# A change to a kernel

A Trainium2 kernel in Tile. Each change is traced through the code before it is run; then its result is given, and at the end why.

## The inputs

From the reference program:

~~~python
kernel_name = 'mk_gps_d1_gnn_r8_e2eb9b'
~~~

The reference program's inputs, by name, type and shape:

~~~text
x: float32 [6250, 256]
src: int32 [106250]
dst: int32 [106250]
edge_attr_64: float32 [106250, 64]
L0_gnn_u: float32 [64, 128]
L0_gnn_W1: float32 [448, 512]
L0_gnn_b1: float32 [512]
L0_gnn_W2: float32 [512, 256]
L0_gnn_b2: float32 [256]
L0_mix_Wq: float32 [4, 256, 256]
L0_mix_Wk: float32 [4, 256, 256]
L0_mix_Wv: float32 [4, 256, 256]
L0_mix_Wo: float32 [4, 256, 256]
L0_mix_bo: float32 [4, 256]
L0_mix_ln1_g: float32 [4, 256]
L0_mix_ln1_b: float32 [4, 256]
L0_mix_W1: float32 [4, 256, 1024]
L0_mix_b1: float32 [4, 1024]
L0_mix_W2: float32 [4, 1024, 256]
L0_mix_b2: float32 [4, 256]
L0_mix_ln2_g: float32 [4, 256]
L0_mix_ln2_b: float32 [4, 256]
L0_ffn_router_w: float32 [32, 256]
L0_ffn_router_b: float32 [32]
L0_ffn_W1: float32 [32, 256, 64]
L0_ffn_b1: float32 [32, 64]
L0_ffn_W2: float32 [32, 64, 256]
L0_ffn_b2: float32 [32, 256]
~~~

## The kernel

This version passes the check below. Parts that the changes do not touch are left out, as marked.

~~~python
from contextlib import ExitStack
import numpy as np
import concourse.bass as bass
import concourse.tile as tile
from concourse import mybir
from concourse._compat import with_exitstack
from concourse.masks import make_identity
F32 = mybir.dt.float32
I32 = mybir.dt.int32
I16 = mybir.dt.int16
BF16 = mybir.dt.bfloat16
U32 = mybir.dt.uint32
AF = mybir.ActivationFunctionType
ALU = mybir.AluOpType
AX = mybir.AxisListType
PSUM = bass.MemoryType.PSUM
DRAM = bass.MemoryType.DRAM
P = 128
N = 6250
D = 256
E = 106250
DE = 64
NT = (N + P - 1) // P
NG = (N + 511) // 512
HEADS, DH = 8, 32
DEPTH = 4
FF = 1024
NHB = FF // P
GH = 512
NX = 32
XH = 64
EPS = 1e-5
QK_SCALE = DH ** -0.25
ET = (E + P - 1) // P
EB = 4
NEB = (ET + EB - 1) // EB
CB = 1
NTAB = 4
TROWS = 6400
TDUMP = NT * P
# ... lines 41 to 48 stand in the diff
C_F1 = 32
C_GB = 64
C_U = 68
NCOL = 69
@with_exitstack
def graph_layer_kernel(ctx, tc, x, src, srct, edge, cols, rows, rwt, gw1, gw2, wq, wk, wv, wo, w1, w2, xw, out):
    nc = tc.nc
    ctx.enter_context(tc.manual_schedule())
    dram = ctx.enter_context(tc.tile_pool(name="dram", bufs=1, space=DRAM))
    const = ctx.enter_context(tc.tile_pool(name="const", bufs=1))
    psum = ctx.enter_context(tc.tile_pool(name="psum", bufs=6, space=PSUM))
    def bank(dtype=F32):
        return psum.tile([P, 512], dtype, name="mm")
    def bank2():
        return psum.tile([P, 2, 512], F32, name="seg", bufs=2)
    ident = const.tile([P, P], F32, name="ident")
    make_identity(nc, ident)
    eps = const.tile([P, 1], F32, name="eps")
    nc.vector.memset(eps, EPS)
    col = const.tile([P, NCOL], F32, name="col")
    lanes = const.tile([P, P], F32, name="lanes")
    nc.gpsimd.iota(lanes, pattern=[[1, P]], base=0, channel_multiplier=0, allow_small_or_imprecise_dtypes=True)
    first = const.tile([P, NX], F32, name="first")
    nc.gpsimd.iota(first, pattern=[[XCAP, NX]], base=0, channel_multiplier=0, allow_small_or_imprecise_dtypes=True)
    free = const.tile([P, NX], F32, name="free")
    spare = const.tile([1, 1], F32, name="spare")
    idle = const.tile([P, P], BF16, name="idle")
    nc.vector.memset(idle, 0.0)
    tabs = [dram.tile([TROWS, DE + 1], F32, name=f"tab{i}") for i in range(NTAB)]
    near = dram.tile([P, ET], I16, name="near")
    xtab = dram.tile([NX * XCAP, XROW], F32, name="xtab")
    def keep_warm(times):
        ps = bank()
        for _ in range(times):
            nc.tensor.matmul(ps, idle, idle[:, :1].to_broadcast([P, 512]), start=True, stop=True)
    keep_warm(28)
    def group(g):
        i0 = 4 * g
        n = min(4, NT - i0)
        r = min(P, N - i0 * P)
        return i0, n, r, i0 * P, min(512, N - i0 * P)
    def pairs(n):
        return [(j, min(2, n - j)) for j in range(0, n, 2)]
    def row_bcast(pool, i0, n, name):
        t = pool.tile([P, n], F32, name=name)
        nc.sync.dma_start(out=t, in_=rows[:, i0:i0 + n].to_broadcast([P, n]))
# ... lines 95 to 97 left out
    def layernorm(small, n, r, source, dest, keep=None):
        st = small.tile([P, 4, 6], F32, name="st")
# ... lines 100 to 102 left out
        for j in range(n):
            nc.vector.bn_stats(out=st[:r, j, :], in_=source(j))
            nc.vector.bn_aggr(out=mv[:r, j, :], in_=st[:r, j, :])
# ... lines 106 to 110 left out
        for j in range(n):
            nc.vector.tensor_scalar(out=dest(j), in0=source(j), scalar1=mv[:r, j, 0:1], scalar2=rs[:r, j:j + 1],
                                    op0=ALU.subtract, op1=ALU.mult)
# ... lines 114 to 125 left out
    qT = qp.tile([P, 2, N], F32, name="qT")
    M = qp.tile([P, 2, D], F32, name="M")
    with ExitStack() as body:
        small = body.enter_context(tc.tile_pool(name="small", bufs=3))
        state = body.enter_context(tc.tile_pool(name="state", bufs=1))
        wff = body.enter_context(tc.tile_pool(name="wff", bufs=1))
        ffp = body.enter_context(tc.tile_pool(name="ffp", bufs=1))
        X = state.tile([P, NT, D], F32, name="X")
# ... lines 134 to 147 left out
        def attn_out(l, g):
            i0, n, r, t0, cnt = group(g)
            for j0, m in pairs(n):
# ... lines 151 to 155 left out
                xs = X[:r, i0 + j0:i0 + j0 + m, :]
                nc.vector.tensor_tensor(out=xs, in0=ps[:r, :m, :], in1=xs, op=ALU.add)
                nc.vector.tensor_tensor(out=xs, in0=xs, in1=BO[l][:r].unsqueeze(1).to_broadcast([r, m, D]), op=ALU.add)
        def attn_out_first(l):
            i0, n, r, t0, cnt = group(0)
            xs = [X[:r, i0 + j0:i0 + j0 + m, :] for j0, m in pairs(n)]
            for x2 in xs:
                nc.vector.tensor_tensor(out=x2, in0=x2, in1=BO[l][:r].unsqueeze(1).to_broadcast([r, 2, D]), op=ALU.add)
            st = small.tile([P, 4, 6], F32, name="st")
# ... lines 165 to 167 left out
            for (j0, m), x2 in zip(pairs(n), xs):
# ... lines 169 to 174 left out
                for j in range(j0, j0 + m):
                    nc.vector.bn_stats(out=st[:r, j, :], in_=X[:r, i0 + j, :])
                    nc.vector.bn_aggr(out=mv[:r, j, :], in_=st[:r, j, :])
# ... lines 178 to 180 left out
            for j in range(n):
                nc.vector.tensor_scalar(out=Z2[0][j][:r], in0=X[:r, i0 + j, :], scalar1=mv[:r, j, 0:1], scalar2=rs[:r, j:j + 1],
                                        op0=ALU.subtract, op1=ALU.mult)
        def norm2(g):
            i0, n, r, t0, cnt = group(g)
            z = [ffp.tile([P, D], F32, name="z2", bufs=4) for _ in range(n)]
            layernorm(small, n, r, lambda j: X[:r, i0 + j, :], lambda j: z[j][:r])
            Z2[g] = z
        def attn_out_t(l, g):
            i0, n, r, t0, cnt = group(g)
# ... lines 191 to 193 left out
        def ff_in(l, g, middle=None):
            i0, n, r, t0, cnt = group(g)
# ... lines 196 to 198 left out
            for b0 in range(0, NHB, m):
# ... lines 200 to 202 left out
                part = [ps[:, i * P:i * P + cnt] if m > 1 else ps[:, :cnt] for i in range(m)]
                for i in range(m):
                    b = b0 + i
                    for k in range(2):
                        nc.tensor.matmul(part[i], w[:, k, b * P:(b + 1) * P], h[:, k, :cnt], start=(k == 0), stop=(k == 1))
                for i in range(m):
                    hid = ffp.tile([P, 512], F32, name="hid", bufs=NHB)
                    c = C_F1 + l * NHB + b0 + i
                    nc.scalar.activation(hid[:, :cnt], part[i], AF.Gelu, bias=col[:, c:c + 1], scale=1.0)
                    HID[g].append(hid)
        def ff_bias(l, g):
            i0, n, r, t0, cnt = group(g)
            xs = X[:r, i0:i0 + n, :]
            nc.vector.tensor_tensor(out=xs, in0=xs, in1=B2[l][:r].unsqueeze(1).to_broadcast([r, n, D]), op=ALU.add)
        def ff_out(l, g, bias=True, then=None):
            i0, n, r, t0, cnt = group(g)
            hid, w = HID.pop(g), FFW["w2", l]
            for j0, m in pairs(n):
# ... lines 221 to 225 left out
                xs = X[:r, i0 + j0:i0 + j0 + m, :]
                nc.vector.tensor_tensor(out=xs, in0=ps[:r, :m, :], in1=xs, op=ALU.add)
                if bias:
                    nc.vector.tensor_tensor(out=xs, in0=xs, in1=B2[l][:r].unsqueeze(1).to_broadcast([r, m, D]), op=ALU.add)
                if then is not None:
                    then(j0, m)
        with ExitStack() as mix:
            wqp = mix.enter_context(tc.tile_pool(name="wqp", bufs=1))
            ap = mix.enter_context(tc.tile_pool(name="ap", bufs=1))
            ep = mix.enter_context(tc.tile_pool(name="ep", bufs=2))
            WQ = {}
            def load_x(g):
                i0, n, r, t0, cnt = group(g)
                nc.sync.dma_start(out=X[:r, i0:i0 + n, :], in_=node_rows(x, i0, n, r))
# ... lines 240 to 250 left out
            def norms_a(g):
                i0, n, r, t0, cnt = group(g)
                st = small.tile([P, 4, 6], F32, name="st")
                mv = small.tile([P, 4, 2], F32, name="mv")
                sd = small.tile([P, 4], F32, name="sd")
                for j in range(n):
                    nc.vector.bn_stats(out=st[:r, j, :], in_=X[:r, i0 + j, :])
                    nc.vector.bn_aggr(out=mv[:r, j, :], in_=st[:r, j, :])
                nc.scalar.activation(sd[:r, :n], mv[:r, :n, 1], AF.Sqrt, bias=eps[:r], scale=1.0)
                LN[g] = mv, sd
            def norms_b(g):
                i0, n, r, t0, cnt = group(g)
# ... lines 263 to 266 left out
                nc.vector.tensor_tensor(out=v1[:r, :n], in0=mv[:r, :n, 1], in1=rs[:r, :n], op=ALU.mult)
                nc.vector.tensor_tensor(out=v1[:r, :n], in0=v1[:r, :n], in1=rs[:r, :n], op=ALU.mult)
                nc.scalar.activation(v1[:r, :n], v1[:r, :n], AF.Sqrt, bias=eps[:r], scale=1.0)
                for j in range(n):
                    nc.vector.tensor_scalar(out=X[:r, i0 + j, :], in0=X[:r, i0 + j, :], scalar1=mv[:r, j, 0:1],
                                            scalar2=rs[:r, j:j + 1], op0=ALU.subtract, op1=ALU.mult)
# ... lines 273 to 275 left out
                for j in range(n):
                    nc.scalar.activation(z[:r, j, :], X[:r, i0 + j, :], AF.Copy, scale=rs1[:r, j:j + 1])
# ... lines 278 to 281 left out
            nc.scalar.activation(wgt, expo, AF.Exp, scale=float(np.log(3.0)))
            norms_a(0)
            norms_b(0)
            srcf = ep.tile([P, ET], F32, name="srcf", bufs=1)
            nc.sync.dma_start(out=srcf.bitcast(I32), in_=src)
            for g in range(3, NG):
                load_x(g)
            nc.vector.tensor_copy(srcf, srcf.bitcast(I32))
            wide = qT[:, 1, N - ET:].bitcast(I32)
            half = qT[:, 1, N - 2 * ET:N - ET].bitcast(I16)[:, :ET]
            nc.sync.dma_start(out=wide, in_=srct.rearrange("o (p t) -> (o p) t", p=P))
            near_row = near.rearrange("(o p) t -> o (p t)", o=1)
            dumpi = ep.tile([P, 1], I32, name="dumpi", bufs=1)
# ... lines 295 to 297 left out
            nc.vector.tensor_scalar(out=twice, in0=wgt, scalar1=2.0, scalar2=None, op0=ALU.mult)
            ebuf = [ep.tile([P, CB * EB, DE + 2], F32, name=f"edge{i}", bufs=1) for i in range(4)]
            for t in ebuf:
                nc.vector.memset(t[:, :, DE:DE + 1], 1.0)
                nc.vector.tensor_copy(t[:, :, DE + 1:], wgt.unsqueeze(1).to_broadcast([P, CB * EB, 1]))
# ... lines 303 to 310 left out
            def clear(e):
                nc.sync.dma_start(out=xtab[e * XCAP:e * XCAP + XCLEAR, :].rearrange("(p r) c -> p r c", p=P),
                                  in_=zero[:, :XROW].unsqueeze(1).to_broadcast([P, XCLEAR // P, XROW]))
            EDGE, ALL, EQ, SUM, PART = {}, {}, {}, {}, {}
            steps = {"load": 0, "match": 0, "split": 0, "sum": 0, "add": 0}
            def edge_load():
# ... lines 317 to 324 left out
                nc.sync.dma_start(out=al[:, :m].rearrange("p m e -> p (m e)"),
                                  in_=near_row[:, t0 * P:(t0 + m) * P].to_broadcast([P, m * P]))
# ... lines 327 to 330 left out
            def edge_match():
# ... lines 332 to 338 left out
                nc.vector.tensor_tensor(out=eq[:, :m], in0=ALL.pop(b)[:, :m],
                                        in1=srcf[:, t0:t0 + m].unsqueeze(2).to_broadcast([P, m, P]), op=ALU.is_equal)
# ... lines 341 to 343 left out
            def edge_split():
# ... lines 345 to 350 left out
                rest = ep.tile([P, EB, DE], F32, name="rest", bufs=3)
                nc.vector.tensor_tensor(out=rest[:, :m], in0=e[:, :m, :DE], in1=upper(e[:, :m, :DE]), op=ALU.subtract)
                low = ep.tile([P, EB, DE], BF16, name="low", bufs=3)
                nc.vector.tensor_tensor(out=low[:, :m], in0=rest[:, :m], in1=upper(rest[:, :m]), op=ALU.subtract)
                PART[b] = upper(rest), low
# ... lines 356 to 371 left out
            def edge_add():
# ... lines 373 to 379 left out
                nc.vector.tensor_scalar(out=a[:, :m], in0=s[:, :m, DE + 1], scalar1=twice, scalar2=dump, op0=ALU.is_ge, op1=ALU.mult)
                row = ep.tile([P, EB], I32, name="row", bufs=4)
                nc.vector.tensor_tensor(out=row[:, :m], in0=srcf[:, t0:t0 + m], in1=a[:, :m], op=ALU.max)
                for i in range(m):
                    nc.gpsimd.indirect_dma_start(
                        out=tabs[i], out_offset=bass.IndirectOffsetOnAxis(ap=row[:, i:i + 1], axis=0),
                        in_=s[:, i, :DE + 1], in_offset=None, compute_op=ALU.add)
# ... lines 387 to 393 left out
            def edges(times=1):
                for _ in range(times):
                    edges_sum()
                    edges_match()
            HT1, EK, QS, KT = {}, {}, {}, {}
            ctxt = {}
            def norm1(g):
                i0, n, r, t0, cnt = group(g)
                z = ap.tile([P, 4, D], F32, name="z1", bufs=3)
                layernorm(small, n, r, lambda j: X[:r, i0 + j, :], lambda j: z[:r, j, :])
                Z1[g] = z
            def norm1_part(g, j0, m):
                i0, n, r, t0, cnt = group(g)
                if j0 == 0:
                    Z1[g] = ap.tile([P, 4, D], F32, name="z1", bufs=3)
                layernorm(small, m, r, lambda j: X[:r, i0 + j0 + j, :], lambda j: Z1[g][:r, j0 + j, :])
            def norm1_t(l, g):
                i0, n, r, t0, cnt = group(g)
                HT1[g] = ap.tile([P, 2, 512], F32, name="hT1") if g + 1 < NG else ffp.tile([P, 2, 512], F32, name="hT2")
                transposed(HT1[g], [Z1[g][:, j, :] for j in range(n)], n, r, cnt, C_G1 + 2 * l, C_B1 + 2 * l)
            def keys(l, g, then=None):
                i0, n, r, t0, cnt = group(g)
# ... lines 416 to 418 left out
                for b in range(2):
# ... lines 420 to 423 left out
                    nc.vector.tensor_reduce(out=gm[:, b:b + 1], in_=ps[:, :cnt], axis=AX.X, op=ALU.max)
# ... lines 425 to 436 left out
                nc.vector.tensor_scalar(out=nb, in0=mx, scalar1=-QK_SCALE, scalar2=None, op0=ALU.mult)
# ... lines 438 to 446 left out
                if g:
                    nc.vector.tensor_tensor(out=ctxt["l"], in0=ctxt["l"], in1=alpha, op=ALU.mult)
# ... lines 449 to 453 left out
            def queries(l, g, which):
                i0, n, r, t0, cnt = group(g)
# ... lines 456 to 463 left out
                if g + 1 < NG:
# ... lines 465 to 469 left out
                nc.vector.tensor_reduce(out=qm[:r, :mh], in_=qp, axis=AX.X, op=ALU.max)
                nc.vector.tensor_tensor(out=q[:r, :mh], in0=qp, in1=qm[:r, :mh].unsqueeze(2).to_broadcast([r, mh, DH]),
# ... lines 472 to 474 left out
            def queries_norm(g, which):
                q, mh = QS[g, which]
                r = group(g)[2]
                sm = small.tile([P, 2 * HEADS], F32, name="sm")
                nc.vector.tensor_reduce(out=sm[:r, :mh], in_=q[:r, :mh], axis=AX.X, op=ALU.add)
                nc.vector.reciprocal(sm[:r, :mh], sm[:r, :mh])
                nc.vector.tensor_tensor(out=q[:r, :mh], in0=q[:r, :mh],
                                        in1=sm[:r, :mh].unsqueeze(2).to_broadcast([r, mh, DH]), op=ALU.mult)
# ... lines 483 to 486 left out
            def keys_t(g):
                i0, n, r, t0, cnt = group(g)
# ... lines 489 to 498 left out
            def queries_t(g, blocks=(0, 1), between=None):
                i0, n, r, t0, cnt = group(g)
# ... lines 501 to 512 left out
            def context(g, blocks=(0, 1)):
                i0, n, r, t0, cnt = group(g)
# ... lines 515 to 523 left out
                else:
                    for b in blocks:
                        nc.vector.scalar_tensor_tensor(out=ctxt["C"][:, b], in0=ctxt["C"][:, b], scalar=alpha[:, b:b + 1],
                                                       in1=ps[:, b], op0=ALU.mult, op1=ALU.add)
# ... lines 528 to 531 left out
            def context_last(l, fill):
                g = NG - 1
                i0, n, r, t0, cnt = group(g)
# ... lines 535 to 538 left out
                for b in range(2):
                    nc.vector.tensor_scalar(out=C[:, b], in0=C[:, b], scalar1=alpha[:, b:b + 1], scalar2=rl[:, b:b + 1],
                                            op0=ALU.mult, op1=ALU.mult)
                ps = [bank()[:, :D] for _ in range(2)]
                for b in range(2):
                    nc.tensor.matmul(ps[b], kt[b][:r, :P], Z1[g][:r, 0, :], start=True, stop=True)
                    nc.vector.scalar_tensor_tensor(out=C[:, b], in0=ps[b], scalar=rl[:, b:b + 1], in1=C[:, b],
                                                   op0=ALU.mult, op1=ALU.add)
                GT = ap.tile([P, 512], F32, name="kt", bufs=2).rearrange("p (k c) -> p k c", k=2)
                gc, bc = C_G1 + 2 * l, C_B1 + 2 * l
                for b in range(2):
                    pt = [bank()[:, :P] for _ in range(2)]
                    for k in range(2):
                        nc.tensor.transpose(pt[k], C[:, b, k * P:(k + 1) * P], ident)
                    nc.scalar.activation(GT[:, 0, b * P:(b + 1) * P], pt[0], AF.Identity, bias=col[:, bc:bc + 1],
                                         scale=col[:, gc:gc + 1])
                    nc.vector.tensor_scalar(out=GT[:, 1, b * P:(b + 1) * P], in0=pt[1], scalar1=col[:, gc + 1:gc + 2],
                                            scalar2=col[:, bc + 1:bc + 2], op0=ALU.mult, op1=ALU.add)
                    if b == 0:
                        fill[0]()
                CT = ap.tile([P, 512], F32, name="ek", bufs=2)[:, :2 * P].rearrange("p (b c) -> p b c", b=2)
                for b in range(2):
                    pv = bank()[:, :P]
                    for k in range(2):
                        nc.tensor.matmul(pv, WQ[l][:, k, 2 * D + b * P:2 * D + (b + 1) * P], GT[:, k, b * P:(b + 1) * P],
                                         start=(k == 0), stop=(k == 1))
                    nc.vector.tensor_tensor(out=CT[:, b], in0=pv, in1=heads, op=ALU.mult)
                for b in range(2):
                    ps = bank()
                    nc.tensor.matmul(ps[:, :D], CT[:, b], FFW["wo", l][:, b, :], start=True, stop=True)
                    nc.scalar.copy(M[:, b], ps[:, :D])
                fill[1]()
            norm1_t(0, 0)
            norms_a(1)
            clear_tabs()
            load_wo(0)
            load_bo(0)
            load_w1(0)
            load_w2(0)
            for g in range(NG - 1):
                if g:
                    keys_t(g - 1)
# ... lines 581 to 587 stand in the diff
                        queries_t(g - 1)
                    queries(0, g, 0)
                    queries(0, g, 1)
                keys(0, g, then=rest)
                for i in range(2):
                    queries_norm(g, i)
                if g:
                    context(g - 1)
                if g == 1:
                    nc.vector.tensor_copy(half, wide)
# ... lines 598 to 611 stand in the diff
                g = NG - 2
                queries_t(g, (0,), between=lambda: keys_t(g + 1))
                context_last(l, (lambda: (queries_norm(g + 1, 0), queries_t(g, (1,))), lambda: queries_t(g + 1)))
            keys(0, NG - 1, then=lambda: queries(0, NG - 1, 0))
            context(NG - 2)
            last_steps(0)
            for l in range(DEPTH - 1):
                attn_out_first(l)
                load_wqkv(l + 1)
                attn_out(l, 1)
                attn_out_t(l, 0)
                edges()
                norm2(1)
                load_wo(l + 1)
                for g in range(NG - 1):
                    def middle():
                        if g == 1:
                            norm2(2)
                        edges()
                        ff_bias(l, g)
                    ff_in(l, g, middle=middle)
                    edges()
                    attn_out_t(l, g + 1)
                    if g:
                        context_t(g - 1)
                    if 0 < g < NG - 2:
                        attn_out(l, g + 2)
                        norm2(g + 2)
                    elif g:
                        load_bo(l + 1)
                    def then(j0, m):
                        norm1_part(g, j0, m)
                        if j0 == 0:
                            edges()
                    ff_out(l, g, bias=False, then=then)
                    if l * (NG - 1) + g < NX:
                        clear(l * (NG - 1) + g)
                    if g:
                        edges_match()
                        context(g - 1)
                    else:
                        attn_out(l, 2)
                        edges_match()
                    norm1_t(l + 1, g)
                    edges_sum()
                    if g + 2 < NG:
# ... lines 658 to 664 stand in the diff
                load_w1(n)
                ff_bias(l, g + 1)
                keys_t(g)
                queries(n, g, 0)
                queries(n, g, 1)
                queries_norm(g, 0)
                ff_out(l, g + 1, bias=False)
                load_w2(n)
                norm1(g + 1)
                queries_norm(g, 1)
                context(g, (0,))
                norm1_t(n, g + 1)
                context(g, (1,))
                keys(n, g + 1, then=lambda: queries(n, g + 1, 0))
                if n + 1 == DEPTH:
                    while steps["add"] < NEB:
                        edges()
                last_steps(n)
            l = DEPTH - 1
        with ExitStack() as gs:
            gw = gs.enter_context(tc.tile_pool(name="gw", bufs=1, reuse_waits="tile"))
            gp = gs.enter_context(tc.tile_pool(name="gp", bufs=1, reuse_waits="tile"))
            gwx = gw.tile([P, 2, GH], F32, name="gwx")
            gwe = gw.tile([P, GH], F32, name="gwe")
            gwu = gw.tile([P, GH], F32, name="gwu")
            gwo = gw.tile([P, GH // P, D], F32, name="gwo")
            gb2 = row_bcast(gw, 2 * DEPTH * D, D, "gb2")
            rb = row_bcast(gw, (2 * DEPTH + 1) * D, NX, "rb")
            rw = gw.tile([P, 2, NX], F32, name="rw")
# ... lines 694 to 700 left out
            before = gw.tile([P, P], BF16, name="before")
            nc.gpsimd.memset(before, 1.0)
            nc.gpsimd.affine_select(out=before, in_=before, compare_op=ALU.is_gt, fill=0.0, base=0,
# ... lines 704 to 706 left out
            nc.vector.tensor_copy(free, first)
            down = gw.tile([P, NX], F32, name="down")
            nc.vector.tensor_scalar(out=down, in0=lanes[:, :NX], scalar1=-1.0, scalar2=float(NX), op0=ALU.mult, op1=ALU.add)
            number = gw.tile([P, NT], I32, name="number")
            nc.gpsimd.iota(number, pattern=[[P, NT]], base=0, channel_multiplier=1)
            XT, ZX, AGG, GT, GHID, ROWS, OH = {}, {}, {}, {}, {}, {}, {}
            def graph_load(g):
                i0, n, r, t0, cnt = group(g)
# ... lines 715 to 726 left out
            def graph_in(g):
                i0, n, r, t0, cnt = group(g)
                xt, tb = XT[g]
                zx = [gp.tile([P, D], F32, name="zx", bufs=4) for _ in range(n)]
                layernorm(small, n, r, lambda j: xt[:r, j, :], lambda j: zx[j][:r])
                nc.vector.tensor_tensor(out=tb[:r, :n, 0:2], in0=tb[:r, :n, 0:2], in1=tb[:r, :n, 2:4], op=ALU.add)
                nc.vector.tensor_tensor(out=tb[:r, :n, 0], in0=tb[:r, :n, 0], in1=tb[:r, :n, 1], op=ALU.add)
                rc = small.tile([P, 4], F32, name="rc")
                nc.vector.tensor_scalar(out=rc[:r, :n], in0=tb[:r, :n, 0, DE], scalar1=1.0, scalar2=None, op0=ALU.max)
                nc.vector.reciprocal(rc[:r, :n], rc[:r, :n])
                ag = tb.rearrange("p j i c -> p j (i c)")
                for h in (1, 0):
                    nc.vector.tensor_tensor(out=ag[:r, :n, h * DE:(h + 1) * DE], in0=ag[:r, :n, :DE],
                                            in1=rc[:r, :n].unsqueeze(2).to_broadcast([r, n, DE]), op=ALU.mult)
                ZX[g], AGG[g] = zx, ag
            def graph_hidden_t(g):
                i0, n, r, t0, cnt = group(g)
                xT = gp.tile([P, 2, 512], F32, name="xT")
                transposed(xT, ZX.pop(g), n, r, cnt)
                ag = AGG.pop(g)
                ps = bank()
                for j in range(n):
                    nc.tensor.transpose(ps[:, j * P:j * P + r], ag[:r, j, :2 * DE], ident[:r, :r])
                aT = gp.tile([P, 512], F32, name="aT")
                nc.vector.tensor_copy(aT[:, :cnt], ps[:, :cnt])
                GT[g] = xT, aT
            def graph_hidden(g):
                i0, n, r, t0, cnt = group(g)
# ... lines 755 to 771 left out
            def graph_rest(g):
                i0, n, r, t0, cnt = group(g)
                xt, _ = XT.pop(g)
                xs = X[:r, i0:i0 + n, :]
                nc.vector.tensor_tensor(out=xs, in0=xs, in1=gb2[:r].unsqueeze(1).to_broadcast([r, n, D]), op=ALU.add)
                nc.vector.tensor_tensor(out=xs, in0=xs, in1=xt[:r, :n, :], op=ALU.add)
            def graph_rows(g, j0, m, ps):
                i0, n, r, t0, cnt = group(g)
                if j0 == 0:
                    rows = gp.tile([P, n, XROW], F32, name="rows" if n > 1 else "rows1")
                    ROWS[g] = rows, gp.tile([P, 4, D], F32, name="z3")
                    nc.vector.tensor_copy(rows[:r, :n, D].bitcast(I32), number[:r, i0:i0 + n])
                rows, z = ROWS[g]
                nc.vector.tensor_tensor(out=rows[:r, j0:j0 + m, :D], in0=ps[:r, :m, :], in1=X[:r, i0 + j0:i0 + j0 + m, :],
                                        op=ALU.add)
                layernorm(small, m, r, lambda j: rows[:r, j0 + j, :D], lambda j: z[:r, j0 + j, :],
                          keep=rows[:, j0:j0 + m, D + 1:])
            def graph_out(g, which=(0, 1)):
                i0, n, r, t0, cnt = group(g)
# ... lines 791 to 798 left out
            def per_expert(r, n, a):
                return a[:r].unsqueeze(1).to_broadcast([r, n, NX])
            def choose_t(g):
                i0, n, r, t0, cnt = group(g)
                rows, z = ROWS[g]
                GT["z", g] = zT = gp.tile([P, 2, 512], F32, name="zT")
                transposed(zT, [z[:, j, :] for j in range(n)], n, r, cnt)
            def choose(g):
                i0, n, r, t0, cnt = group(g)
# ... lines 808 to 812 left out
                def per_node(a):
                    return a[:r, :n].unsqueeze(2).to_broadcast([r, n, NX])
# ... lines 815 to 817 left out
                nc.vector.tensor_reduce(out=best[:r, :n], in_=lg[:r, :n], axis=AX.X, op=ALU.max)
                nc.vector.tensor_tensor(out=lg[:r, :n], in0=lg[:r, :n], in1=per_node(best), op=ALU.is_equal)
                nc.vector.tensor_tensor(out=lg[:r, :n], in0=lg[:r, :n], in1=per_expert(r, n, down), op=ALU.mult)
                nc.vector.tensor_reduce(out=best[:r, :n], in_=lg[:r, :n], axis=AX.X, op=ALU.max)
                oh = gp.tile([P, 4, NX], BF16, name="oh")
                nc.vector.tensor_tensor(out=oh[:r, :n], in0=per_expert(r, n, down), in1=per_node(best), op=ALU.is_equal)
                OH[g] = oh, lg, best
            def route(g):
                i0, n, r, t0, cnt = group(g)
                rows, z = ROWS.pop(g)
# ... lines 828 to 831 left out
                for j in range(n - 1):
                    nc.tensor.matmul(ps[:r, j + 1:], ones[:r, :r], oh[:r, j:j + 1].to_broadcast([r, n - 1 - j, NX]),
# ... lines 834 to 836 left out
                nc.vector.tensor_tensor(out=lg[:r, :n], in0=ps[:r], in1=per_expert(r, n, free), op=ALU.add)
                nc.vector.tensor_tensor(out=free, in0=tot, in1=free, op=ALU.add)
                nc.vector.tensor_tensor(out=lg[:r, :n], in0=lg[:r, :n], in1=oh[:r, :n], op=ALU.mult)
                nc.vector.tensor_reduce(out=best[:r, :n], in_=lg[:r, :n], axis=AX.X, op=ALU.add)
                to = small.tile([P, 4], I32, name="to")
                nc.vector.tensor_copy(to[:r, :n], best[:r, :n])
                for j in range(n):
                    st = nc.gpsimd.indirect_dma_start(
                        out=xtab, out_offset=bass.IndirectOffsetOnAxis(ap=to[:r, j:j + 1], axis=0),
                        in_=rows[:r, j, :], in_offset=None)
                    tc.declare_no_dep(st.ins, group="xtab", reason="rows of other nodes")
                    tc.add_to_no_dep_group("xtab", st.ins)
                    nc.gpsimd.memset(spare, 0.0)
# ... lines 850 to 857 left out
            graph_in(0)
            for g in range(NG - 1):
                ff_in(l, g)
                if g:
                    graph_in(g)
                attn_out_t(l, g + 1)
                if g:
                    graph_out(g - 1)
                graph_hidden_t(g)
                graph_load(g + 1)
                ff_out(l, g)
                graph_rest(g)
                if g:
                    choose_t(g - 1)
                else:
                    graph_bias()
                if g + 2 < NG:
                    attn_out(l, g + 2)
                    norm2(g + 2)
                if g:
                    choose(g - 1)
                if g + 3 == NG:
                    attn.close()
                    tw = ctx.enter_context(tc.tile_pool(name="tw", bufs=1, side="right", reuse_waits="tile"))
                    for e in range(NX // 2):
                        expert_weights(e)
                    hbuf = [tw.tile([P, 2 * P], F32, name=f"xh{i}") for i in range(2)]
                    for t in hbuf:
                        nc.gpsimd.memset(t[XH:, :], 0.0)
                        nc.gpsimd.memset(t[XH:XH + 1, :], 1.0)
                    mine2 = tw.tile([P, 4], F32, name="mine2")
                    nc.gpsimd.iota(mine2[:, :2], pattern=[[1, 2]], base=0, channel_multiplier=2, allow_small_or_imprecise_dtypes=True)
                    nc.gpsimd.iota(mine2[:, 2:3], pattern=[[0, 1]], base=0, channel_multiplier=1, allow_small_or_imprecise_dtypes=True)
                    tok = tw.tile([P, 2 * NX + MOST], I32, name="tok")
                    nc.gpsimd.iota(tok, pattern=[[0, 2 * NX + MOST]], base=N, channel_multiplier=0)
# ... lines 893 to 907 stand in the diff
            graph_rest(g)
            ps = bank().rearrange("p (j d) -> p j d", j=2)
            for b, h in enumerate(HID.pop(g)):
                nc.tensor.matmul(ps[:r, 0, :], h[:, :r], FFW["w2", l][:, b, :], start=(b == 0), stop=False)
            choose_t(g - 1)
            choose(g - 1)
            for b, h in enumerate(GHID[g]):
                nc.tensor.matmul(ps[:r, 0, :], h[:, :r], gwo[:, b, :], start=False, stop=(b == GH // P - 1))
            route(g - 1)
            graph_rows(g, 0, 1, ps)
            keep_warm(9)
            choose_t(g)
            keep_warm(1)
            choose(g)
            keep_warm(6)
            route(g)
            keep_warm(24)
    mp = ctx.enter_context(tc.tile_pool(name="mp", bufs=1, reuse_waits="tile"))
    ld = ctx.enter_context(tc.tile_pool(name="ld", bufs=3, reuse_waits="tile"))
    count = mp.tile([P, NX], F32, name="count")
    nc.vector.tensor_tensor(out=count, in0=free, in1=first, op=ALU.subtract)
    used = mp.tile([P, NX, 2], I32, name="used")
    for t in range(2):
        nc.vector.tensor_scalar(out=used[:, :, t], in0=count, scalar1=mine2[:, t:t + 1], scalar2=None, op0=ALU.is_gt)
    XG, Z, ZT, HX = {}, {}, {}, {}
# ... lines 933 to 938 stand in the diff
    nc.vector.tensor_scalar(out=more_i, in0=more_i, scalar1=7, scalar2=None, op0=ALU.arith_shift_right)
# ... lines 940 to 947 stand in the diff
    nc.vector.tensor_scalar(out=sel, in0=ends, scalar1=mine, scalar2=None, op0=ALU.is_le)
    nc.vector.tensor_reduce(out=which, in_=sel, axis=AX.X, op=ALU.add)
    nc.vector.tensor_scalar(out=which, in0=which, scalar1=float(NX - 1), scalar2=None, op0=ALU.min)
    nc.vector.tensor_scalar(out=sel, in0=lanes[:, :NX], scalar1=which, scalar2=None, op0=ALU.is_equal)
    skip = mp.tile([P, NX], F32, name="skip")
    nc.vector.tensor_tensor(out=skip, in0=ends, in1=more, op=ALU.subtract)
    at = mp.tile([P, 4], F32, name="at")
    nc.vector.tensor_tensor(out=skip, in0=skip, in1=sel, op=ALU.mult)
    nc.vector.tensor_reduce(out=at[:, 0:1], in_=skip, axis=AX.X, op=ALU.add)
    nc.vector.tensor_tensor(out=at[:, 0:1], in0=mine, in1=at[:, 0:1], op=ALU.subtract)
    nc.vector.tensor_scalar(out=at[:, 0:1], in0=at[:, 0:1], scalar1=2.0, scalar2=float(P), op0=ALU.add, op1=ALU.mult)
    nc.vector.tensor_tensor(out=sel, in0=sel, in1=count, op=ALU.mult)
    nc.vector.tensor_reduce(out=at[:, 2:3], in_=sel, axis=AX.X, op=ALU.add)
    nc.vector.tensor_tensor(out=at[:, 2:3], in0=at[:, 2:3], in1=at[:, 0:1], op=ALU.subtract)
    nc.vector.scalar_tensor_tensor(out=at[:, 1:2], in0=at[:, 2:3], scalar=0.0, in1=at[:, 0:1], op0=ALU.is_gt, op1=ALU.mult)
    of = mp.tile([P, 3], I32, name="of")
    nc.vector.tensor_copy(of[:, 0:1], which)
    nc.vector.scalar_tensor_tensor(out=of[:, 1:2], in0=which, scalar=float(XCAP), in1=at[:, 1:2], op0=ALU.mult, op1=ALU.add)
    nc.vector.tensor_copy(of[:, 2:3], ends[:, NX - 1:])
    used2 = mp.tile([P, MOST], I32, name="used2")
# ... lines 968 to 1006 stand in the diff
        nc.sync.dma_start(out=XW2[s], in_=xw[bass.ds(e, 1), :, :].rearrange("o p c -> (o p) c"))
    def other_load(s):
        t = ld.tile([P, XROW], F32, name="xg", bufs=SOME)
        a = nc.values_load(of[s:s + 1, 1:2], engines=[nc.sync.engine], min_val=0, max_val=NX * XCAP - P, skip_runtime_bounds_check_because="the table holds no other")
        nc.sync.dma_start(out=t, in_=xtab[bass.ds(a, P), :])
        XG["more", s] = t.unsqueeze(1)
    def parts(s):
        if isinstance(s, tuple):
            i = s[1]
            return 1, XW2[i], used2[:, i:i + 1], tok[:, 2 * NX + i:2 * NX + i + 1]
        return 2, XWT[s], used[:, s], tok[:, 2 * s:2 * s + 2]
    def expert_z(s):
# ... lines 1019 to 1024 stand in the diff
        nc.vector.copy_predicated(out=to, mask=mask, data=xg[:, :, D].bitcast(I32))
    def expert_t(s):
        n = parts(s)[0]
        z = Z.pop(s)
        ps = bank().rearrange("p (k c) -> p k c", k=2)
        for t in range(n):
            zv = z[:, t].rearrange("p (c k) -> p c k", k=2)
            for k in range(2):
                nc.tensor.transpose(ps[:, k, t * P:(t + 1) * P], zv[:, :, k], ident)
        ZT[s] = zT = ld.tile([P, 2, 2 * P], F32, name="zT")
        nc.scalar.copy(zT[:, :, :n * P], ps[:, :, :n * P])
    def expert_hidden(s, turn):
        n, w, mask, to = parts(s)
        zT = ZT.pop(s)
        ps = bank()
        for k in range(2):
            nc.tensor.matmul(ps[:XH, :n * P], w[:, k * XH:(k + 1) * XH], zT[:, k, :n * P], start=(k == 0), stop=(k == 1))
        h = hbuf[turn % 2]
        nc.scalar.activation(h[:XH, :n * P], ps[:XH, :n * P], AF.Relu, bias=w[:XH, XW - 1:], scale=1.0)
        HX[s] = h
    def expert_out(s):
        n, w, mask, to = parts(s)
        xg = XG.pop(s)
        h = HX.pop(s)
        ps = bank().rearrange("p (t d) -> p t d", t=2)
        for t in range(n):
            nc.tensor.matmul(ps[:, t], h[:, t * P:(t + 1) * P], w[:, 2 * XH:2 * XH + D], start=True, stop=True)
        o = ld.tile([P, 2, D], F32, name="o", bufs=8)
        nc.vector.scalar_tensor_tensor(out=o[:, :n], in0=ps[:, :n], scalar=0.0, in1=xg[:, :, :D], op0=ALU.max, op1=ALU.add)
        for t in range(n):
            st = nc.gpsimd.indirect_dma_start(out=out, out_offset=bass.IndirectOffsetOnAxis(ap=to[:, t:t + 1], axis=0),
# ... lines 1056 to 1061 stand in the diff
        expert_z(slots[0])
        for s in range(m + 2):
            if s + 1 < m:
                expert_z(slots[s + 1])
            if s < m:
                expert_t(slots[s])
            if 1 <= s < m + 1:
                expert_hidden(slots[s - 1], s - 1)
            if s >= 2:
                expert_out(slots[s - 2])
            if between is not None:
                between(s)
    def loads(s):
        if s == 0:
# ... lines 1076 to 1082 stand in the diff
    left = nc.values_load(of[0:1, 2:3], min_val=0, max_val=MOST)
    with tc.If(left > SOME):
        def ahead(s):
            i = SOME + 6 + s
            if i < MOST:
                other_weights(i)
                other_load(i)
        for i in range(SOME, SOME + 6):
            other_weights(i)
            other_load(i)
        experts([("more", i) for i in range(SOME, MOST)], ahead)
def _laid_out(i):
    src = np.concatenate([i["src"], np.full(P * ET - E, N, i["src"].dtype)]).reshape(P, ET)
    edge = i["edge_attr_64"]
    edge = np.concatenate([edge, np.zeros((P * ET - E, DE), edge.dtype)]).reshape(P, ET, DE)
    def cols(a):
        return np.asarray(a).reshape(-1, P).T
    col = np.concatenate([cols(i[f"L0_mix_{n}"]) for n in ("ln1_g", "ln1_b", "ln2_g", "ln2_b", "b1")]
                         + [cols(i["L0_gnn_b1"]), cols(i["L0_gnn_u"][0])], axis=1)
    row = np.concatenate([np.asarray(i[n]).reshape(-1)
                          for n in ("L0_mix_bo", "L0_mix_b2", "L0_gnn_b2", "L0_ffn_router_b")])[None]
    b1 = np.asarray(i["L0_ffn_b1"])
    xw2 = np.concatenate([i["L0_ffn_W2"], i["L0_ffn_b2"][:, None, :]], axis=1)
    xw2 = np.concatenate([xw2, np.concatenate([b1, np.zeros((NX, 1), b1.dtype)], axis=1)[:, :, None]], axis=2)
    xw2 = np.concatenate([xw2, np.zeros((NX, P - XH - 1, D + 1), b1.dtype)], axis=1)
    xw = np.concatenate([np.asarray(i["L0_ffn_W1"]).reshape(NX, P, 2 * XH), xw2], axis=2)
    return {
        "x": i["x"], "src": src, "srct": src.T.reshape(1, -1), "edge": edge, "cols": col, "rows": row, "rwt": np.asarray(i["L0_ffn_router_w"]).T,
        "gw1": i["L0_gnn_W1"], "gw2": i["L0_gnn_W2"], "wq": i["L0_mix_Wq"], "wk": i["L0_mix_Wk"], "wv": i["L0_mix_Wv"],
        "wo": i["L0_mix_Wo"], "w1": i["L0_mix_W1"], "w2": i["L0_mix_W2"], "xw": xw,
    }
def kernel(**inputs):
# ... lines 1115 to 1122 left out
    args.append(nc.dram_tensor("out_x", (N, D), F32, kind="ExternalOutput").ap())
# ... lines 1124 to 1127 left out
~~~

## The check

Each version is built for the chip and then run in the instruction-level simulator with its race detector on. The run must end, and the outputs must be finite and agree with the reference within bounds. A version can fail by a data race, a semaphore race, a deadlock, NaN or inf, wrong values, a read of memory that it has not written, or a refusal by the build. The simulator fills memory that was never written with NaN and refuses most reads of bytes that still belong to an earlier tile. Tile gives a tile its slot at its first write; tiles of one tag take their slots in the order in which the code first writes them, while other ready work may be reordered; a deadlock over slots is found when the kernel is built.

## Change 1, to the kernel above

~~~diff
--- before.py
+++ after.py
@@ -41,8 +41,7 @@
 SOME = 12
 MOST = N // P - 1
 XCAP = 50 * P
-XCLEAR = 8 * P
-NBIG = N // (XCLEAR + 1)
+XCLEAR = 2 * P
 XROW = D + 3
 XW = 2 * XH + D + 1
 C_G1, C_B1, C_G2, C_B2 = 0, 8, 16, 24
@@ -581,7 +580,7 @@
                 else:
                     keep_warm(6)
                 norms_b(g + 1)
-                if g + 2 < NG:
+                if g and g + 2 < NG:
                     norms_a(g + 2)
                 def rest():
                     if g:
@@ -598,14 +597,15 @@
                     nc.sync.dma_start(out=near, in_=half)
                     edge_load()
                     edge_load()
-                elif g == 3:
+                elif g == 5:
                     edge_match()
                     edge_split()
                     edge_load()
+                elif g == 7:
                     edge_match()
                     edge_split()
-                elif g > 3:
-                    edges()
+                if g == 0:
+                    norms_a(2)
                 norm1_t(0, g + 1)
             keys_t(NG - 2)
             def last_steps(l):
@@ -658,7 +658,7 @@
                         qk(l + 1, g)
                     else:
                         keys(l + 1, g)
-                    edges(2 - g % 2)
+                    edges(1 if g % 4 == 3 else 2)
                 g = NG - 2
                 n = l + 1
                 ff_in(l, g + 1)
@@ -893,15 +893,16 @@
                 elif g + 2 == NG:
                     for e in range(NX // 2, NX):
                         expert_weights(e)
+                if g + 2 == NG:
+                    graph_in(g + 1)
                 graph_hidden(g)
                 if g:
                     route(g - 1)
             g = NG - 1
             r = group(g)[2]
             ff_in(l, g)
-            graph_in(g)
+            graph_hidden_t(g)
             graph_out(g - 1, (0,))
-            graph_hidden_t(g)
             graph_hidden(g)
             graph_out(g - 1, (1,))
             ff_bias(l, g)
@@ -933,6 +934,8 @@
     for e in range(NX):
         XG[e] = mp.tile([P, 2, XROW], F32, name=f"xg{e}")
         nc.sync.dma_start(out=XG[e], in_=xtab[e * XCAP:e * XCAP + 2 * P, :].rearrange("(p t) c -> p t c", t=2))
+    one_row = mp.tile([P, NX], F32, name="one_row")
+    nc.vector.memset(one_row, 1.0)
     mine = mine2[:, 2:3]
     more_i = mp.tile([P, NX], I32, name="more_i")
     nc.vector.tensor_scalar(out=more_i, in0=count, scalar1=float(P - 1), scalar2=None, op0=ALU.add)
@@ -940,8 +943,6 @@
     more = mp.tile([P, NX], F32, name="more")
     nc.vector.tensor_scalar(out=more, in0=more_i, scalar1=-2.0, scalar2=0.0, op0=ALU.add, op1=ALU.max)
     ends = mp.tile([P, NX], F32, name="ends")
-    one_row = mp.tile([P, NX], F32, name="one_row")
-    nc.vector.memset(one_row, 1.0)
     nc.vector.tensor_tensor_scan(out=ends, data0=one_row, data1=more, initial=0.0, op0=ALU.mult, op1=ALU.add)
     which = mp.tile([P, 1], F32, name="which")
     sel = mp.tile([P, NX], F32, name="sel")
@@ -968,39 +969,9 @@
     ps = bank()
     nc.tensor.transpose(ps[:, :MOST], at[:MOST, 2:3].to_broadcast([MOST, P]), ident[:MOST, :MOST])
     nc.vector.tensor_scalar(out=used2, in0=ps[:, :MOST], scalar1=mine, scalar2=None, op0=ALU.is_gt)
+    bits = mp.tile([P, MOST], I32, name="bits")
+    nc.vector.tensor_scalar(out=bits, in0=used2, scalar1=-1.0, scalar2=None, op0=ALU.mult)
     keep_warm(20)
-    big = mp.tile([P, NX], F32, name="big")
-    nth = mp.tile([P, NX], F32, name="nth")
-    nc.vector.tensor_scalar(out=big, in0=count, scalar1=float(XCLEAR), scalar2=None, op0=ALU.is_gt)
-    nc.vector.tensor_tensor_scan(out=nth, data0=one_row, data1=big, initial=0.0, op0=ALU.mult, op1=ALU.add)
-    each = mp.tile([P, NBIG, NX], F32, name="each")
-    part = mp.tile([P, NBIG, NX], F32, name="part")
-    full = [P, NBIG, NX]
-    nc.vector.tensor_tensor(out=each, in0=nth.unsqueeze(1).to_broadcast(full),
-                            in1=lanes[:, 1:NBIG + 1].unsqueeze(2).to_broadcast(full), op=ALU.is_equal)
-    nc.vector.tensor_tensor(out=each, in0=each, in1=big.unsqueeze(1).to_broadcast(full), op=ALU.mult)
-    own = mp.tile([P, NBIG], F32, name="own")
-    row = mp.tile([P, NBIG], F32, name="row")
-    nc.vector.tensor_tensor(out=part, in0=each, in1=count.unsqueeze(1).to_broadcast(full), op=ALU.mult)
-    nc.vector.tensor_reduce(out=own, in_=part, axis=AX.X, op=ALU.add)
-    nc.vector.tensor_tensor(out=part, in0=each, in1=free.unsqueeze(1).to_broadcast(full), op=ALU.mult)
-    nc.vector.tensor_reduce(out=row, in_=part, axis=AX.X, op=ALU.add)
-    rest = mp.tile([P, NBIG], I32, name="rest")
-    nc.vector.tensor_scalar(out=rest, in0=own, scalar1=-1.0, scalar2=None, op0=ALU.mult)
-    nc.vector.tensor_scalar(out=rest, in0=rest, scalar1=P - 1, scalar2=None, op0=ALU.bitwise_and)
-    nc.vector.tensor_scalar(out=own, in0=rest, scalar1=mine, scalar2=float(1 << 21), op0=ALU.is_le, op1=ALU.mult)
-    nc.vector.tensor_tensor(out=row, in0=row, in1=own, op=ALU.add)
-    blank = mp.tile([P, XROW], F32, name="blank")
-    nc.gpsimd.memset(blank, 0.0)
-    rows_i = mp.tile([P, NBIG], I32, name="rows_i")
-    nc.vector.tensor_scalar(out=rows_i, in0=row, scalar1=mine, scalar2=None, op0=ALU.add)
-    def blank_rows():
-        for k in range(NBIG):
-            st = nc.gpsimd.indirect_dma_start(out=xtab, out_offset=bass.IndirectOffsetOnAxis(ap=rows_i[:, k:k + 1], axis=0),
-                                              in_=blank, in_offset=None, bounds_check=NX * XCAP - 1, oob_is_err=False)
-            tc.declare_no_dep(st.ins, group="blank", reason="rows of other experts")
-            tc.add_to_no_dep_group("blank", st.ins)
-            nc.gpsimd.memset(spare, 0.0)
     def other_weights(s):
         XW2[s] = ld.tile([P, XW], F32, name="w", bufs=SOME)
         e = nc.values_load(of[s:s + 1, 0:1], engines=[nc.sync.engine], min_val=0, max_val=NX - 1, skip_runtime_bounds_check_because="the table holds no other")
@@ -1019,6 +990,10 @@
         n, w, mask, to = parts(s)
         xg = XG[s]
         Z[s] = z = ld.tile([P, 2, D], F32, name="z")
+        if isinstance(s, tuple):
+            i = s[1]
+            nc.vector.tensor_tensor(out=xg.bitcast(I32), in0=xg.bitcast(I32), in1=bits[:, i:i + 1].unsqueeze(2).to_broadcast([P, 1, XROW]),
+                                    op=ALU.bitwise_and)
         for t in range(n):
             nc.vector.tensor_scalar(out=z[:, t], in0=xg[:, t, :D], scalar1=xg[:, t, D + 1:D + 2], scalar2=xg[:, t, D + 2:D + 3],
                                     op0=ALU.subtract, op1=ALU.mult)
@@ -1056,6 +1031,7 @@
                                               in_=o[:, t], in_offset=None, bounds_check=N - 1, oob_is_err=False)
             tc.declare_no_dep(st.ins, group="out", reason="rows of other nodes")
             tc.add_to_no_dep_group("out", st.ins)
+            nc.gpsimd.memset(spare, 0.0)
     XW2 = {}
     def experts(slots, between=None):
         m = len(slots)
@@ -1076,7 +1052,6 @@
             for i in range(SOME):
                 other_weights(i)
         elif s == 12:
-            blank_rows()
             for i in range(SOME):
                 other_load(i)
     experts(list(range(NX)) + [("more", i) for i in range(SOME)], loads)
~~~

### Trace

1. The hunks, in order.
 - (a) `XCLEAR` goes from 8 to 2 times P; `NBIG` goes.
 - (b) `norms_a(2)` moves from mid-iteration 0 to its end (tags `st`, `mv`, `sd`).
 - (c) The first match/split/load steps move from g=3 to g=5 and g=7; the `edges()` for g>3 go.
 - (d) `edges(2 - g % 2)` becomes 1 or 2 by `g % 4`.
 - (e) `graph_in(12)` moves into iteration 11, and `graph_hidden_t(12)` ahead of `graph_out(11, (0,))` (tags `zx`, `xT`, `aT`).
 - (f) `one_row` moves earlier.
 - (g) The blanking block goes; `bits` [P, 47] I32 is new.
 - (h) `expert_z` ANDs `xg` in place with `bits`.
 - (i) A `memset(spare)` follows each output scatter.
 - (j) The `blank_rows()` call goes.

2. Hunk (b): is `LN[2]` present when read? NG = 13. Trip 0 runs `norms_b(1)`, then at its end `norms_a(2)`. Trip 1 runs `norms_b(2)` and then `norms_a(3)`, because `g and g + 2 < NG` holds. Trip 10 runs `norms_a(12)`; trip 11 runs `norms_b(12)`. Each group gets one `norms_a` before its `norms_b`. At most two sets of `mv`/`sd` live at once against bufs=3. The moved call reads X group 2, loaded before the loop over `range(3, NG)` as the printed lines imply. No gap here.

3. Hunk (c): do the pipeline counters still fit? Trip 1 loads blocks 0 and 1. Trip 5 matches and splits 0, then loads 2. Trip 7 matches and splits 1. The state is load=3, match=2, split=2, as after the old trip 3, in the same internal order. `rest` and `low` hold two live parts with bufs=3. Slots of `ALL` rotate in the old order. `if g == 0` is a separate statement from the `elif` chain, so trips 1, 5 and 7 still take their branches.

4. Does `half` or `wide` get overwritten before its use? ET = 831, so `half` starts at column 6250-1662 = 4588, inside group 8, whose `queries_t(8)` runs at trip 9. `near` was stored from `half` at trip 1, and later loads read `near`, not qT. The delayed matches read tiles in `ep`, so the shift does not touch qT.

5. Hunk (d): does every edge block get added? NEB = 208. The old calls were 8 in the first mix loop plus 3*(1+12*4+18) = 201, giving 209. The new ones are 3*(1+48+21) = 210, because only g=3, 7 and 11 give 1. Starting from match=2, the old count already passed 208, so bounds inside the hidden step functions must already operate. The final `while steps["add"] < NEB: edges()` fills any remainder before the tables are read. All blocks are added.

6. Hunk (e): `graph_in(12)` at g=11 reads `XT[12]`, made by `graph_load(12)` earlier in that iteration. It writes one `zx` (n=1); the four of group 11 were popped by `graph_hidden_t(11)` earlier. Its `ag` is the `tb` tile from that load. `xt` is still kept, since only `graph_rest(12)` pops it. The pair `choose(10)` and `route(10)` now has this layernorm between them; `route` uses `oh`, `lg`, `best`, while `graph_in(12)` uses, among others, `st`, `mv`, `rs` and `rc`. The allocation of `best` is in left-out lines and is not guessed at.

7. `graph_hidden_t(12)` takes the single `xT` and `aT`. Their last reader, `graph_hidden(11)`, was issued at the end of iteration 11. `graph_out(11, (0,))` needs `GHID[11]`, not `xT`. Therefore neither of these two slots waits on a later instruction; the PSUM banks of `mm` that these helpers take are each evacuated within the helper. No cycle appears.

8. Hunk (f) and space: `one_row` is written before its scan. The removed tiles `each`, `part`, `blank` and others outweigh 188 bytes of `bits`. `big`, `nth`, `own`, `row`, `rows_i` have no later printed reader, and `NBIG` has none.

9. Hunks (a) and (g): what do the table loads read? The first 256 rows of each expert go into `XG[e]`, and `clear` writes rows e*6400 to e*6400+255 with [P, 2, 259]. Those are covered. `other_load` reads 128 rows from row 256 on. With a count of, for example, 300, rows 256 to 299 are scattered, and rows 300 to 383 are now never written. The old version cleared them. Average load is 6250/32 = 195, so counts above 256 are likely. Thus NaN fill reaches `t` through a DMA. This is the central question: does it reach arithmetic?

10. Hunk (h): `used2[p, i]` is 1 when `at[i, 2] > p`, with `at[:, 2]` = count minus start. `bits` = used2 * -1.0, computed in fp32 and converted to int32: 0 or -1, all ones. For the example count-256 = 44, so partitions 0..43 keep their bits and 44..127 become 0. The AND is on VectorE with int32 views of all three operands. The Trainium skill's page on DVE scalar operands and raw-bit mode says AND is exact on the 32-bit lane with raw bits passed, so NaN patterns give 0 and payloads survive. The broadcast is [P,1,1] to [P,1,259] and matches `xg`.

11. Is any float read of `xg` ahead of the AND? In `expert_z` the AND stands before the `tensor_scalar` loop and `copy_predicated`. `expert_t` reads `z`; `expert_out` reads `xg` after. The in-place result is tracked by Tile. Masked rows give (0-0)*0 = 0, so no NaN reaches the transpose. For unused slots `at[:, 2]` is at most 0 and `at[:, 1]` is 0, so row 31*6400 is loaded: in range, cleared, and masked anyway. The highest index i is 46 and `bits` has 47 columns.

12. Masked partitions keep `tok` = N = 6250, beyond `bounds_check=N - 1`, so nothing lands for them. The stale zero rows produce no output.

13. Hunk (i): `spare` [1,1] is written on GpSimd only; repeated writes fall on the same core and partition. The memset carries no reader. Inside `tc.If` it uses a const tile, so no slot is taken.

14. Hunk (j): without `blank_rows`, the loads of `xtab` need only the scatters and clears, still tracked by Tile against the DRAM tile. Removing the blanks also removes their writes, so no unordered pair arises.

15. Weighing: everything traced keeps order and values. The riskiest access is the DMA in `other_load` copying unwritten rows of `xtab`. If the check objects to a DMA moving such bytes, the failure would be a read of unwritten memory; the printed description says the fill is NaN, and the line `op=ALU.bitwise_and` removes it before any float use. The forecast is a pass, with that DMA as the main doubt.

Verdict before the run: it passes the check (chance of passing: 68 in 100).

### Result

The version produced NaN or inf.

~~~text
NonfiniteError: xtab_86 has 19943 nan elements, 60.15625%
~~~

## Trying a fix

Steps 9 and 15 found it: `other_load` copies `xtab` rows past the count. Its `[P, XROW]` source has 128 * 259 elements; 19943 = 77 * 259, and 77/128 = 60.15625%. The load itself must name only written rows; the later AND cannot supply that.

~~~diff
--- before.py
+++ after.py
@@ -961,4 +961,6 @@
     nc.vector.tensor_reduce(out=at[:, 2:3], in_=sel, axis=AX.X, op=ALU.add)
     nc.vector.tensor_tensor(out=at[:, 2:3], in0=at[:, 2:3], in1=at[:, 0:1], op=ALU.subtract)
+    nc.vector.tensor_scalar(out=at[:, 3:4], in0=at[:, 2:3], scalar1=-float(P), scalar2=0.0, op0=ALU.add, op1=ALU.min)
+    nc.vector.tensor_tensor(out=at[:, 0:1], in0=at[:, 0:1], in1=at[:, 3:4], op=ALU.add)
     nc.vector.scalar_tensor_tensor(out=at[:, 1:2], in0=at[:, 2:3], scalar=0.0, in1=at[:, 0:1], op0=ALU.is_gt, op1=ALU.mult)
     of = mp.tile([P, 3], I32, name="of")
@@ -969,5 +971,7 @@
     ps = bank()
     nc.tensor.transpose(ps[:, :MOST], at[:MOST, 2:3].to_broadcast([MOST, P]), ident[:MOST, :MOST])
-    nc.vector.tensor_scalar(out=used2, in0=ps[:, :MOST], scalar1=mine, scalar2=None, op0=ALU.is_gt)
+    back = mp.tile([P, 1], F32, name="back")
+    nc.vector.tensor_scalar(out=back, in0=mine, scalar1=-1.0, scalar2=float(P - 1), op0=ALU.mult, op1=ALU.add)
+    nc.vector.tensor_scalar(out=used2, in0=ps[:, :MOST], scalar1=back, scalar2=None, op0=ALU.is_gt)
     bits = mp.tile([P, MOST], I32, name="bits")
     nc.vector.tensor_scalar(out=bits, in0=used2, scalar1=-1.0, scalar2=None, op0=ALU.mult)
~~~

A partial block now starts at count - 128, so all its rows are scattered or cleared ones. With k rows left, `used2` keeps the last k partitions, exactly the rows not handled before; full and unused blocks stay as they were. Column 3 of `at` had no printed use, and `back` costs little beside the removed tiles. The remaining risk is a second fault behind the first: the int32 AND, or the reordered earlier phases. Chance of passing: 84 in 100.

The patched version passed the check.

The run confirms that loading only scattered or cleared rows closes the fault; it was not run on a chip, and no run tested the new mask or the kept AND alone. The patch cures the fault and adds no order. It gives up none of the change but reads some rows twice. "must name only written rows" is too strong: filling the rows before the load would also do. The AND now meets finite rows, so `bits` could go.

## Why change 1 failed

By the result, this check rejects NaN in a DMA's source, whatever masks it later. Before the change, `XCLEAR = 8 * P` and the scatter from `blank` wrote such rows ahead of the load.

A chip would likely not be harmed (not run): the Trainium skill's raw-bit page makes the AND exact, so masked rows are zero before float use, and their `tok` stays N, which `bounds_check=N - 1` drops.

The trace in hindsight. Step 9 found the right bytes, then put the wrong question, "does it reach arithmetic?". Steps 10 and 11 answered that one correctly, since the AND does precede every compute read. Neither tested whether the DMA itself may read NaN.

Step 15 named that doubt and set it aside with `op=ALU.bitwise_and`, an instruction that runs after the flagged read. The check names "a read of memory that it has not written" as a failure, with no condition on later arithmetic. The order in the code, `nc.sync.dma_start(out=t, in_=xtab[bass.ds(a, P), :])` first and the AND later, showed that the mask could not protect the source.

Step 9's own average, 195 tokens per expert, made a partial third tile plausible; how many of its rows are filled depends on routing and could not be counted. The patched version moves the block's start instead, and its pass showed no second fault.

To carry over. When a change stops clearing a DRAM table and masks the loaded tile instead, check every row that the load DMA reads, not only what arithmetic sees: this checker rejects NaN at the DMA's source, before any mask on the SBUF copy can act.
